# A change to a kernel

A Trainium2 kernel in raw Bass. Each change is traced through the code before it is run; then its result is given, and at the end why.

## The reference

~~~python
import numpy as np
import jax
import jax.numpy as jnp
def _softmax(x, axis=-1):
    return jax.nn.softmax(x, axis=axis)
def _gelu(x):
    return jax.nn.gelu(x, approximate=True)
def _silu(x):
    return jax.nn.silu(x)
def _sigmoid(x):
    return jax.nn.sigmoid(x)
def _layernorm(x, axis=-1, eps=1e-05):
    m = jnp.mean(x, axis=axis, keepdims=True)
    v = jnp.var(x, axis=axis, keepdims=True)
    return (x - m) / jnp.sqrt(v + eps)
def _scatter_add(tgt, idx, src, axis=0):
    return tgt.at[idx].add(src)
def _segment_sum(src, seg, n):
    return jax.ops.segment_sum(src, seg, n)
kernel_name = 'mk_rec_standalone_d1_rec_r8_242de6'
def setup_inputs(seed: int=0):
    np.random.seed(seed)
    _w = jnp.asarray
    def _rec_inputs():
        import jax
        import jax.numpy as jnp
        _rk = jax.random.key(seed)
        r_x = -0.000718957 + 1.00057 * jax.random.normal(jax.random.fold_in(_rk, 1), (512, 40, 32), jnp.float32)
        return r_x
    r_x = _rec_inputs()
    def _L0_rec_setup():
        import jax, jax.numpy as jnp
        import numpy as np
        B, F0, D = (256, 40, 32)
        LAYER0, LAYER1 = (128, 128)
        key = jax.random.key(seed)
        k1, k2, k3 = jax.random.split(key, 3)
        x = jax.random.normal(k1, (B, F0, D), dtype=jnp.float32)
        W0 = jax.random.normal(k2, (F0, F0, LAYER0), dtype=jnp.float32) * 0.05
        b0 = jnp.zeros((LAYER0,), dtype=jnp.float32)
        W1 = jax.random.normal(k3, (F0, LAYER0 // 2, LAYER1), dtype=jnp.float32) * 0.05
        b1 = jnp.zeros((LAYER1,), dtype=jnp.float32)
        return {'x': x, 'W0': W0, 'b0': b0, 'W1': W1, 'b1': b1}
    _L0_rec_all = _L0_rec_setup()
    _L0_rec_in = {k: v for k, v in _L0_rec_all.items() if k in ('W0', 'b0', 'W1', 'b1')}
    del _L0_rec_all
    return {'r_x': r_x, 'L0_rec_W0': _L0_rec_in['W0'], 'L0_rec_b0': _L0_rec_in['b0'], 'L0_rec_W1': _L0_rec_in['W1'], 'L0_rec_b1': _L0_rec_in['b1']}
def reference(r_x, L0_rec_W0, L0_rec_b0, L0_rec_W1, L0_rec_b1):
    import jax
    import jax.numpy as jnp
    def _L0_rec_ref(x, W0, b0, W1, b1):
        import jax, jax.numpy as jnp
        import numpy as np
        B, F0, D = (256, 40, 32)
        LAYER0, LAYER1 = (128, 128)
        h0 = jax.nn.relu(jnp.einsum('bid,bjd,ijs->bsd', x, x, W0) + b0[None, :, None])
        half = LAYER0 // 2
        next_hidden, direct0 = (h0[:, :half, :], h0[:, half:, :])
        direct1 = jax.nn.relu(jnp.einsum('bid,bjd,ijs->bsd', x, next_hidden, W1) + b1[None, :, None])
        result = jnp.concatenate([direct0, direct1], axis=1)
        return jnp.sum(result, axis=-1)
    y = _L0_rec_ref(r_x, L0_rec_W0, L0_rec_b0, L0_rec_W1, L0_rec_b1)
    return y
_drawn_inputs = setup_inputs
def setup_inputs(seed=0):
    import zlib
    import numpy as np
    out = dict(_drawn_inputs(seed))
    spreads = {'L0_rec_b0': (0.0, 0.312), 'L0_rec_b1': (0.0, 0.1)}
    factors = {}
    for name, (base, spread) in spreads.items():
        noise = np.random.default_rng([zlib.crc32(name.encode()), seed]).standard_normal(out[name].shape)
        drawn = base * np.exp(spread * noise) if base else spread * noise
        out[name] = jnp.asarray(drawn.astype(out[name].dtype))
    for name, factor in factors.items():
        out[name] = (out[name] * factor).astype(out[name].dtype)
    return out
~~~

## The kernel

This version passes the check below.

~~~python
from contextlib import ExitStack
import numpy as np
import concourse.bass as bass
from concourse import mybir
B, F, D = 512, 40, 32
S0, S1 = 128, 128
HALF = S0 // 2
N = B * D
NC = 512
CHUNKS = N // NC
BC = NC // D
XR = 2 * F
ROT = 128 // F
K0 = ROT * F
T0 = (F // 2 + 1) // ROT
K1 = 128
T1 = F * HALF // K1
T = T0 + T1
POOL, DVE, NATIVE = "pool", "dve", "native"
LAG = 6
RING = 3
BC_SLOTS, PROD_SLOTS, HI_SLOTS, LO_SLOTS = 3, 6, 14, 7
def _0(i, mode=DVE):
    return (0, tuple(t for t in (2 * i, 2 * i + 1) if t < T0), mode, 2 if i < 2 else 1)
def _1(i, mode=POOL):
    return (1, (2 * i, 2 * i + 1), mode, 0)
FULL = [_0(2), _1(0), _1(1), _0(3), _1(2), _1(3), _1(4), _1(5), _0(0), _1(6), _1(7), _0(1), _1(8), _1(9)]
PLACES = len(FULL)
def only(ahead, modes={}):
    return [p[:2] + (modes.get(p[3], p[2]), p[3]) if p[3] in ahead else None for p in FULL]
PHASES = {
    "pre": only((2,), {2: NATIVE}),
    "first": only((1, 2), {1: NATIVE}),
    "full": FULL,
    "late": only((0, 1)),
    "last": only((0,)),
}
PHASE_OF = {-2: "pre", -1: "first", CHUNKS - 2: "late", CHUNKS - 1: "last"}
WAYS = (POOL, DVE, NATIVE)
def phase_of(c):
    return PHASE_OF.get(c, "full") if isinstance(c, int) else "full"
def counted(phase, k, ways):
    return sum(p is not None and p[2] in ways for p in PHASES[phase][:k])
def done(c, k=PLACES, ways=WAYS):
    if isinstance(c, int):
        return sum(counted(phase_of(b), PLACES, ways) for b in range(-2, c)) + counted(phase_of(c), k, ways)
    before = counted("pre", PLACES, ways) + counted("first", PLACES, ways) + counted("full", k, ways)
    return counted("full", PLACES, ways) * c + before
def slot(u, k, slots):
    return ((1 + u) % RING * PLACES + k) % slots
def last_user(c, k, slots, ways):
    while True:
        k -= slots
        if k < 0:
            c, k = c - 1, k + PLACES
        if isinstance(c, int) and c < -2:
            return None
        pair = PHASES[phase_of(c)][k]
        if pair is not None and pair[2] in ways:
            return c, k, pair[2]
def rows_of(layer):
    return K1 if layer else K0
def sel_tables():
    sel = np.zeros((XR, T, 128), np.float32)
    for half in range(2):
        for t in range(T0):
            for p in range(K0):
                sel[2 * ((p // ROT + ROT * t + p % ROT) % F) + half, t, p] = 1
        for t in range(T1):
            for p in range(K1):
                sel[2 * (2 * t + p // HALF) + half, T0 + t, p] = 1
    p = np.arange(128)
    flags = np.stack([p % 2 == 1, p % ROT > 0, p % ROT < ROT - 1], 1).astype(np.float32)
    return sel, flags
def build(nc, xT, w0_ij, w0_ji, w1, b0, b1, sel_dram, flags_dram, yT):
    f32, f32r = mybir.dt.float32, mybir.dt.float32r
    ALU, ACT = mybir.AluOpType, mybir.ActivationFunctionType
    AX = mybir.AxisListType.X
    with ExitStack() as ctx:
        def sb(name, shape, dt=f32):
            return ctx.enter_context(nc.sbuf_tensor(name, shape, dt))
        def ps(name, shape):
            return ctx.enter_context(nc.psum_tensor(name, shape, f32))
        def sem(name):
            return ctx.enter_context(nc.semaphore(name))
        w = sb("w", [128, T, S0])
        w_hi = sb("w_hi", [128, T, S0], f32r)
        w_lo = sb("w_lo", [128, T, S0], f32r)
        sel = sb("sel", [XR, T, 128], f32r)
        flags = sb("flags", [128, 3])
        bias0 = sb("bias0", [128, 1])
        bias0h = sb("bias0h", [128, 1])
        bias1 = sb("bias1", [128, 1])
        x_rows = sb("x_rows", [XR, RING, NC])
        x_cut = sb("x_cut", [XR, NC], f32r)
        x_half = sb("x_half", [XR, RING, NC], f32r)
        x_left = sb("x_left", [128, RING, NC])
        h = sb("h", [128, RING, NC])
        direct0 = sb("direct0", [128, RING, NC])
        direct1 = sb("direct1", [128, RING, NC])
        prod = sb("prod", [128, PROD_SLOTS, 2, NC])
        prod_hi = sb("prod_hi", [128, HI_SLOTS, 2, NC], f32r)
        prod_lo = sb("prod_lo", [128, LO_SLOTS, 2, NC], f32r)
        y0 = sb("y0", [128, B])
        y1 = sb("y1", [128, B])
        flat = prod[:].rearrange("p s e n -> p (s e n)")
        sel_in = flat[:XR, :T * 128].rearrange("p (t s) -> p t s", s=128)
        w0_back = flat[:, T * 128:(T + T0) * 128].rearrange("p (t s) -> p t s", s=S0)
        bc = ps("bc", [128, BC_SLOTS, 2, NC])
        acc0 = ps("acc0", [128, NC])
        acc1 = ps("acc1", [128, NC])
        sel_loaded, w0_loaded, w1_loaded, bias_loaded = sem("sel_loaded"), sem("w0_loaded"), sem("w1_loaded"), sem("bias_loaded")
        x_rows_loaded = [sem(f"x_rows_loaded{i}") for i in range(RING)]
        x_left_loaded = [sem(f"x_left_loaded{i}") for i in range(RING)]
        sel_ready = sem("sel_ready")
        w0_summed, w0_hi_ready, w0_ready = sem("w0_summed"), sem("w0_hi_ready"), sem("w0_ready")
        w1_hi_ready, w1_ready = sem("w1_hi_ready"), sem("w1_ready")
        x_cut_ready = sem("x_cut_ready")
        x_half_ready = sem("x_half_ready")
        bc_ready = sem("bc_ready")
        prod_ready = sem("prod_ready")
        hi_ready = sem("hi_ready")
        pool_lo_ready = sem("pool_lo_ready")
        dve_lo_ready = sem("dve_lo_ready")
        pair_done = sem("pair_done")
        h_ready = sem("h_ready")
        direct0_ready = sem("direct0_ready")
        direct1_ready = sem("direct1_ready")
        y_ready = sem("y_ready")
        y_stored = sem("y_stored")
        block = ctx.enter_context(nc.Block())
        def turns(engine, turn):
            turn(-2, -3, 0)
            turn(-1, -2, 0)
            turn(0, -1, 0)
            loops = (CHUNKS - 3) // RING
            with engine.Fori(0, loops) as it:
                for u in range(RING):
                    turn(it * RING + (1 + u), u, it)
            for c in range(1 + RING * loops, CHUNKS):
                turn(c, (c - 1) % RING, (c - 1) // RING)
        def ring(u, ahead=0):
            return (1 + u + ahead) % RING
        def filling(u, it, ahead):
            return it + ((1 + u + ahead) // RING + 1)
        def has_layer0(c):
            return not isinstance(c, int) or -1 <= c < CHUNKS - 1
        def has_before(c):
            return not isinstance(c, int) or c >= 1
        def makes_x(c):
            return not isinstance(c, int) or -1 <= c < CHUNKS - 3
        def wait_halves_free(engine, c, k, slots):
            user = last_user(c, k, slots, (POOL, DVE))
            if user is not None:
                engine.wait_ge(pair_done, done(user[0], user[1] + 1))
        @block.sync
        def _(sp):
            def load_chunk(c, i):
                x_of = xT[:, bass.ds(c * NC, NC)].unsqueeze(1)
                sp.dma_start(x_rows[:, i, :], x_of.broadcast_to([F, 2, NC])).then_inc(x_rows_loaded[i], 16)
                sp.dma_start(x_left[:K0, i, :], x_of.broadcast_to([F, ROT, NC])).then_inc(x_left_loaded[i], 16)
            sp.dma_start(sel_in, sel_dram).then_inc(sel_loaded, 16)
            for c in range(RING):
                load_chunk(c, c)
            def refill(c, i):
                sp.wait_ge(x_half_ready, c - (RING - 1))
                sp.wait_ge(prod_ready, done(c - (RING + 1)))
                load_chunk(c, i)
            loops = (CHUNKS - RING - 1) // RING
            refill(RING, 0)
            with sp.Fori(0, loops) as it:
                for u in range(RING):
                    refill(it * RING + (RING + 1 + u), (1 + u) % RING)
            for c in range(RING + 1 + RING * loops, CHUNKS):
                refill(c, c % RING)
            sp.wait_ge(y_ready, 1)
            sp.dma_start(yT[:HALF, :], y0[HALF:, :]).then_inc(y_stored, 16)
            sp.dma_start(yT[HALF:, :], y1[:]).then_inc(y_stored, 16)
            sp.wait_ge(y_stored, 32)
        @block.gpsimd
        def _(pool):
            def halve(c, i):
                pool.wait_ge(x_cut_ready, c + 1)
                nc.gpsimd.tensor_tensor(x_half[:, i, :], x_rows[:, i, :], x_cut[:].bitcast(f32),
                                        ALU.subtract).then_inc(x_half_ready, 1)
            halve(0, 0)
            halve(1, 1)
            def turn(c, u, it):
                for k, pair in enumerate(PHASES[phase_of(c)]):
                    if pair is not None and pair[2] == POOL:
                        p, hi, lo = slot(u, k, PROD_SLOTS), slot(u, k, HI_SLOTS), slot(u, k, LO_SLOTS)
                        pool.wait_ge(hi_ready, done(c, k + 1, (POOL, DVE)))
                        wait_halves_free(pool, c, k, LO_SLOTS)
                        nc.gpsimd.tensor_tensor(prod_lo[:, lo], prod[:, p], prod_hi[:, hi].bitcast(f32),
                                                ALU.subtract).then_inc(pool_lo_ready, 1)
                    if k == X_AT and makes_x(c):
                        if has_before(c) or c == 0:
                            pool.wait_ge(bc_ready, done(c))
                        halve(c + 3, ring(u, 3))
            turns(pool, turn)
        @block.scalar
        def _(act):
            act.dma_start(w[:K0, :T0, :], w0_ij).then_inc(w0_loaded, 16)
            act.dma_start(w0_back[:K0], w0_ji).then_inc(w0_loaded, 16)
            act.dma_start(flags[:], flags_dram).then_inc(bias_loaded, 16)
            act.dma_start(bias0[:], b0).then_inc(bias_loaded, 16)
            act.dma_start(bias0h[:HALF], b0[:HALF]).then_inc(bias_loaded, 16)
            act.dma_start(bias0h[HALF:], b0[:HALF]).then_inc(bias_loaded, 16)
            act.dma_start(bias1[:], b1).then_inc(bias_loaded, 16)
            act.dma_start(w[:, T0:, :], w1).then_inc(w1_loaded, 16)
            def cut(c, i, times):
                act.wait_ge(x_rows_loaded[i], times * 16)
                if not isinstance(c, int) or c > 0:
                    act.wait_ge(x_half_ready, c)
                nc.scalar.activation(x_cut[:], x_rows[:, i, :], ACT.Copy, scale=flags[:XR, 0:1]).then_inc(x_cut_ready, 1)
            act.wait_ge(bias_loaded, 80)
            cut(0, 0, 1)
            act.wait_ge(sel_loaded, 16)
            nc.scalar.copy(sel[:], sel_in).then_inc(sel_ready, 1)
            act.wait_ge(w0_summed, 1)
            nc.scalar.copy(w_hi[:K0, :T0, :], w[:K0, :T0, :]).then_inc(w0_hi_ready, 1)
            cut(1, 1, 1)
            def read_acc0(c, i, pairs):
                act.wait_ge(pair_done, pairs)
                nc.scalar.activation(h[:HALF, i, :], acc0[:HALF, :], ACT.Relu, bias=bias0h[:HALF])
                nc.scalar.activation(h[HALF:, i, :], acc0[:HALF, :], ACT.Relu, bias=bias0h[HALF:]).then_inc(h_ready, 1)
                nc.scalar.activation(direct0[HALF:, i, :], acc0[HALF:, :], ACT.Relu, bias=bias0[HALF:]).then_inc(direct0_ready, 1)
            def read_acc1(c, i):
                act.wait_ge(pair_done, done(c))
                nc.scalar.activation(direct1[:, i, :], acc1[:], ACT.Relu, bias=bias1[:]).then_inc(direct1_ready, 1)
            def turn(c, u, it):
                for k, pair in enumerate(PHASES[phase_of(c)]):
                    if pair is not None and pair[2] != NATIVE:
                        layer, tiles, mode, ahead = pair
                        rows, nt, hi = rows_of(layer), len(tiles), slot(u, k, HI_SLOTS)
                        act.wait_ge(prod_ready, done(c, k + 1))
                        wait_halves_free(act, c, k, HI_SLOTS)
                        of = bc[:rows, slot(u, k, BC_SLOTS), :nt, :] if mode == DVE else prod[:rows, slot(u, k, PROD_SLOTS), :nt, :]
                        nc.scalar.copy(prod_hi[:rows, hi, :nt, :], of).then_inc(hi_ready, 1)
                    if k == ACC1_AT and has_before(c):
                        read_acc1(c - 1, ring(u, -1))
                    if k == ACC0_AT and has_layer0(c):
                        read_acc0(c + 1, ring(u, 1), done(c, LAYER0_END))
                    if k == X_AT and makes_x(c):
                        cut(c + 3, ring(u, 3), filling(u, it, 3))
                if isinstance(c, int) and c == -1:
                    act.wait_ge(w1_loaded, 16)
                    nc.scalar.copy(w_hi[:, T0:, :], w[:, T0:, :]).then_inc(w1_hi_ready, 1)
                if isinstance(c, int) and c == CHUNKS - 1:
                    read_acc1(c, ring(u))
            turns(act, turn)
        @block.vector
        def _(dve):
            dve.wait_ge(w0_loaded, 32)
            dve.wait_ge(bias_loaded, 80)
            for t, flag in ((0, 1), (T0 - 1, 2)):
                nc.vector.scalar_tensor_tensor(w[:K0, t, :], w0_back[:K0, t, :], flags[:K0, flag:flag + 1],
                                               w[:K0, t, :], ALU.mult, ALU.add)
            nc.vector.tensor_tensor(w[:K0, 1:T0 - 1, :], w[:K0, 1:T0 - 1, :], w0_back[:K0, 1:T0 - 1, :],
                                    ALU.add).then_inc(w0_summed, 1)
            dve.wait_ge(w0_hi_ready, 1)
            nc.vector.tensor_tensor(w_lo[:K0, :T0, :], w[:K0, :T0, :], w_hi[:K0, :T0, :].bitcast(f32),
                                    ALU.subtract).then_inc(w0_ready, 1)
            def reduce0(c, i):
                dve.wait_ge(direct0_ready, c + 1)
                nc.vector.tensor_reduce(y0[HALF:, bass.ds(c * BC, BC)],
                                        direct0[HALF:, i, :].rearrange("p (b d) -> p b d", d=D), AX, ALU.add)
            def reduce1(c, i):
                dve.wait_ge(direct1_ready, c + 1)
                return nc.vector.tensor_reduce(y1[:, bass.ds(c * BC, BC)],
                                               direct1[:, i, :].rearrange("p (b d) -> p b d", d=D), AX, ALU.add)
            def low(c, u, k, tiles):
                nt, hi, lo = len(tiles), slot(u, k, HI_SLOTS), slot(u, k, LO_SLOTS)
                dve.wait_ge(hi_ready, done(c, k + 1, (POOL, DVE)))
                wait_halves_free(dve, c, k, LO_SLOTS)
                nc.vector.tensor_tensor(prod_lo[:K0, lo, :nt, :], bc[:K0, slot(u, k, BC_SLOTS), :nt, :],
                                        prod_hi[:K0, hi, :nt, :].bitcast(f32), ALU.subtract).then_inc(dve_lo_ready, 1)
            def turn(c, u, it):
                places = PHASES[phase_of(c)]
                owed = None
                for k, pair in enumerate(places):
                    if pair is not None:
                        layer, tiles, mode, ahead = pair
                        rows, nt, i = rows_of(layer), len(tiles), ring(u, ahead)
                        b, p = slot(u, k, BC_SLOTS), slot(u, k, PROD_SLOTS)
                        dve.wait_ge(bc_ready, done(c, k + 1))
                        if layer == 0 and tiles[0] == 0:
                            dve.wait_ge(x_left_loaded[i], filling(u, it, ahead) * 16)
                        if layer == 1 and tiles[0] == 0:
                            dve.wait_ge(h_ready, c + 1)
                        if mode != DVE:
                            user = last_user(c, k, PROD_SLOTS, (POOL, NATIVE))
                            if user is not None and user[2] == POOL:
                                dve.wait_ge(pool_lo_ready, done(user[0], user[1] + 1, (POOL,)))
                            elif user is not None:
                                dve.wait_ge(pair_done, done(user[0], user[1] + 1))
                        fixed = (h if layer else x_left)[:rows, i, :].unsqueeze(1).broadcast_to([rows, nt, NC])
                        to = bc[:rows, b, :nt, :] if mode == DVE else prod[:rows, p, :nt, :]
                        nc.vector.tensor_tensor(to, bc[:rows, b, :nt, :], fixed, ALU.mult).then_inc(prod_ready, 1)
                        if mode == DVE:
                            owed = k
                    if owed is not None and (owed < k or k + 1 == PLACES or places[k + 1] is None):
                        low(c, u, owed, places[owed][1])
                        owed = None
                    if k == REDUCE0_AT and has_layer0(c):
                        reduce0(c + 1, ring(u, 1))
                    if k == REDUCE1_AT and has_before(c):
                        reduce1(c - 1, ring(u, -1))
                if isinstance(c, int) and c == -1:
                    dve.wait_ge(w1_hi_ready, 1)
                    nc.vector.tensor_tensor(w_lo[:, T0:, :], w[:, T0:, :], w_hi[:, T0:, :].bitcast(f32),
                                            ALU.subtract).then_inc(w1_ready, 1)
                if isinstance(c, int) and c == CHUNKS - 1:
                    reduce1(c, ring(u)).then_inc(y_ready, 1)
            turns(dve, turn)
        @block.tensor
        def _(pe):
            def broadcast(c, u, k):
                pair = PHASES[phase_of(c)][k]
                if pair is None:
                    return
                layer, tiles, mode, ahead = pair
                i, b = ring(u, ahead), slot(u, k, BC_SLOTS)
                if layer == 0 and tiles[0] == 0:
                    pe.wait_ge(x_half_ready, c + ahead + 1)
                user = last_user(c, k, BC_SLOTS, WAYS)
                if user is not None and user[2] == DVE:
                    pe.wait_ge(dve_lo_ready, done(user[0], user[1] + 1, (DVE,)))
                elif user is not None:
                    pe.wait_ge(prod_ready, done(user[0], user[1] + 1))
                for e, t in enumerate(tiles):
                    last = nc.tensor.matmul(bc[:rows_of(layer), b, e, :], sel[:, layer * T0 + t, :rows_of(layer)],
                                            x_half[:, i, :], start=True, stop=True)
                last.then_inc(bc_ready, 1)
            def contract(c, u, k):
                pair = PHASES[phase_of(c)][k]
                if pair is None:
                    return
                layer, tiles, mode, ahead = pair
                rows, acc = rows_of(layer), acc1 if layer else acc0
                p, hi, lo = slot(u, k, PROD_SLOTS), slot(u, k, HI_SLOTS), slot(u, k, LO_SLOTS)
                first, final = tiles[0] == 0, tiles[-1] == (T1 if layer else T0) - 1
                if first and layer == 0:
                    if isinstance(c, int) and c == -2:
                        pe.wait_ge(w0_ready, 1)
                    else:
                        pe.wait_ge(direct0_ready, c + ahead)
                if first and layer == 1:
                    if isinstance(c, int) and c == 0:
                        pe.wait_ge(w1_ready, 1)
                    else:
                        pe.wait_ge(direct1_ready, c)
                if mode == NATIVE:
                    pe.wait_ge(prod_ready, done(c, k + 1))
                    for e, t in enumerate(tiles):
                        last = nc.tensor.matmul(acc[:], w[:rows, layer * T0 + t, :], prod[:rows, p, e, :],
                                                start=(first and e == 0), stop=(final and e == len(tiles) - 1))
                else:
                    pe.wait_ge(hi_ready, done(c, k + 1, (POOL, DVE)))
                    for e, t in enumerate(tiles):
                        nc.tensor.matmul(acc[:], w_hi[:rows, layer * T0 + t, :], prod_hi[:rows, hi, e, :],
                                         start=(first and e == 0), stop=False)
                        nc.tensor.matmul(acc[:], w_lo[:rows, layer * T0 + t, :], prod_hi[:rows, hi, e, :],
                                         start=False, stop=False)
                    lo_ready = pool_lo_ready if mode == POOL else dve_lo_ready
                    pe.wait_ge(lo_ready, done(c, k + 1, (mode,)))
                    for e, t in enumerate(tiles):
                        last = nc.tensor.matmul(acc[:], w_hi[:rows, layer * T0 + t, :], prod_lo[:rows, lo, e, :],
                                                start=False, stop=(final and e == len(tiles) - 1))
                last.then_inc(pair_done, 1)
            pe.wait_ge(sel_ready, 1)
            def turn(c, u, it):
                if isinstance(c, int) and c == -2:
                    for k in range(LAG):
                        broadcast(c, u, k)
                for k in range(PLACES):
                    if k + LAG < PLACES:
                        broadcast(c, u, k + LAG)
                    elif not isinstance(c, int) or c < CHUNKS - 1:
                        broadcast(c + 1, u + 1, k + LAG - PLACES)
                    contract(c, u, k)
            turns(pe, turn)
LAYER0_END = 1 + next(k for k, p in enumerate(FULL) if p[0] == 0 and p[1][-1] == T0 - 1)
ACC1_AT = 4
ACC0_AT = 8
REDUCE1_AT = 6
REDUCE0_AT = 10
X_AT = 11
def kernel(r_x, L0_rec_W0, L0_rec_b0, L0_rec_W1, L0_rec_b1):
    import concourse.bacc as bacc
    from concourse.bass_utils import run_bass_kernel_spmd
    f32 = mybir.dt.float32
    x, w0, w1 = np.asarray(r_x), np.asarray(L0_rec_W0), np.asarray(L0_rec_W1)
    p, q = np.ogrid[:K0, :T0]
    i = p // ROT + 0 * q
    j = (i + ROT * q + p % ROT) % F
    sel, flags = sel_tables()
    arrays = {
        "x_dram": np.ascontiguousarray(x.transpose(1, 0, 2).reshape(F, N)),
        "w0_ij_dram": np.ascontiguousarray(w0[i, j]),
        "w0_ji_dram": np.ascontiguousarray(w0[j, i]),
        "w1_dram": np.ascontiguousarray(w1.reshape(T1, K1, S1).transpose(1, 0, 2)),
        "b0_dram": np.asarray(L0_rec_b0).reshape(S0, 1),
        "b1_dram": np.asarray(L0_rec_b1).reshape(S1, 1),
        "sel_dram": sel,
        "flags_dram": flags,
    }
    nc = bacc.Bacc("TRN2", target_bir_lowering=False, num_devices=1)
    d = {k: nc.dram_tensor(k, v.shape, f32, kind="ExternalInput").ap() for k, v in arrays.items()}
    y = nc.dram_tensor("y_dram", (S0 - HALF + S1, B), f32, kind="ExternalOutput").ap()
    build(nc, d["x_dram"], d["w0_ij_dram"], d["w0_ji_dram"], d["w1_dram"], d["b0_dram"],
          d["b1_dram"], d["sel_dram"], d["flags_dram"], y)
    r = run_bass_kernel_spmd(nc, [arrays], core_ids=[0])
    return np.ascontiguousarray(r.results[0]["y_dram"].T)
~~~

## The check

Each version is built for the chip and then run in the instruction-level simulator with its race detector on. The run must end, and the outputs must be finite and agree with the reference within bounds. A version can fail by a data race, a semaphore race, a deadlock, NaN or inf, wrong values, a read of memory that it has not written, or a refusal by the build. The simulator fills memory that was never written with NaN and refuses most reads of bytes that still belong to an earlier tile. The race detector takes semaphore waits and drains, with what follows from them, as order. Queue order serves between TensorE's matmuls and transposes, except in the row-tile case below; on another engine it does not order a compute instruction's write after an earlier compute instruction's read, whatever the distance. It also counts as data races, when nothing orders them, two engines on one PSUM bank and 32-partition quadrant, reads included; two matmuls from different row tiles of one tiling mode into one bank and quadrant; and two Pool instructions in which different Q7 cores both read or both write the same 16 partitions, the cores being counted from each operand's start partition. A wait on an engine's compute instruction covers its earlier compute instructions. Most reads of SBUF or PSUM bytes last written under another tensor's name are refused, padding included.

## Change 1, to the kernel above

~~~diff
--- before.py
+++ after.py
@@ -17,25 +17,23 @@
 T1 = F * HALF // K1
 T = T0 + T1
 POOL, DVE, NATIVE = "pool", "dve", "native"
-LAG = 6
+LAG = 5
 RING = 3
 BC_SLOTS, PROD_SLOTS, HI_SLOTS, LO_SLOTS = 3, 6, 14, 7
 def _0(i, mode=DVE):
     return (0, tuple(t for t in (2 * i, 2 * i + 1) if t < T0), mode, 2 if i < 2 else 1)
 def _1(i, mode=POOL):
     return (1, (2 * i, 2 * i + 1), mode, 0)
-FULL = [_0(2), _1(0), _1(1), _0(3), _1(2), _1(3), _1(4), _1(5), _0(0), _1(6), _1(7), _0(1), _1(8), _1(9)]
+FULL = [_0(2), _1(0), _1(1), _0(3), _1(2), _1(3), _1(4), _1(5), _0(0), _1(6), _1(7), _0(1), _1(8), _1(9, NATIVE)]
 PLACES = len(FULL)
-def only(ahead, modes={}):
-    return [p[:2] + (modes.get(p[3], p[2]), p[3]) if p[3] in ahead else None for p in FULL]
+START = [_0(i, NATIVE)[:3] + (1,) for i in range(4)] + [_0(0), _0(1)]
 PHASES = {
-    "pre": only((2,), {2: NATIVE}),
-    "first": only((1, 2), {1: NATIVE}),
+    "first": [None] * (PLACES - len(START)) + START,
     "full": FULL,
-    "late": only((0, 1)),
-    "last": only((0,)),
+    "late": [p if p[3] < 2 else None for p in FULL],
+    "last": [p if p[3] < 1 else None for p in FULL],
 }
-PHASE_OF = {-2: "pre", -1: "first", CHUNKS - 2: "late", CHUNKS - 1: "last"}
+PHASE_OF = {-1: "first", CHUNKS - 2: "late", CHUNKS - 1: "last"}
 WAYS = (POOL, DVE, NATIVE)
 def phase_of(c):
     return PHASE_OF.get(c, "full") if isinstance(c, int) else "full"
@@ -43,8 +41,8 @@
     return sum(p is not None and p[2] in ways for p in PHASES[phase][:k])
 def done(c, k=PLACES, ways=WAYS):
     if isinstance(c, int):
-        return sum(counted(phase_of(b), PLACES, ways) for b in range(-2, c)) + counted(phase_of(c), k, ways)
-    before = counted("pre", PLACES, ways) + counted("first", PLACES, ways) + counted("full", k, ways)
+        return sum(counted(phase_of(b), PLACES, ways) for b in range(-1, c)) + counted(phase_of(c), k, ways)
+    before = counted("first", PLACES, ways) + counted("full", k, ways)
     return counted("full", PLACES, ways) * c + before
 def slot(u, k, slots):
     return ((1 + u) % RING * PLACES + k) % slots
@@ -53,7 +51,7 @@
         k -= slots
         if k < 0:
             c, k = c - 1, k + PLACES
-        if isinstance(c, int) and c < -2:
+        if isinstance(c, int) and c < -1:
             return None
         pair = PHASES[phase_of(c)][k]
         if pair is not None and pair[2] in ways:
@@ -72,7 +70,7 @@
     p = np.arange(128)
     flags = np.stack([p % 2 == 1, p % ROT > 0, p % ROT < ROT - 1], 1).astype(np.float32)
     return sel, flags
-def build(nc, xT, w0_ij, w0_ji, w1, b0, b1, sel_dram, flags_dram, yT):
+def build(nc, xT, w0_ij, w0_ji, w1, sel_dram, columns_dram, yT):
     f32, f32r = mybir.dt.float32, mybir.dt.float32r
     ALU, ACT = mybir.AluOpType, mybir.ActivationFunctionType
     AX = mybir.AxisListType.X
@@ -87,34 +85,36 @@
         w_hi = sb("w_hi", [128, T, S0], f32r)
         w_lo = sb("w_lo", [128, T, S0], f32r)
         sel = sb("sel", [XR, T, 128], f32r)
-        flags = sb("flags", [128, 3])
-        bias0 = sb("bias0", [128, 1])
-        bias0h = sb("bias0h", [128, 1])
-        bias1 = sb("bias1", [128, 1])
+        columns = sb("columns", [128, 6])
+        is_low, rotated, short = (columns[:, i:i + 1] for i in range(3))
+        bias0, bias0h, bias1 = (columns[:, i:i + 1] for i in range(3, 6))
         x_rows = sb("x_rows", [XR, RING, NC])
         x_cut = sb("x_cut", [XR, NC], f32r)
         x_half = sb("x_half", [XR, RING, NC], f32r)
         x_left = sb("x_left", [128, RING, NC])
-        h = sb("h", [128, RING, NC])
-        direct0 = sb("direct0", [128, RING, NC])
-        direct1 = sb("direct1", [128, RING, NC])
+        outputs = sb("outputs", [128, 3, RING, NC])
+        h = outputs[:, 0]
+        direct0 = outputs[:, 1]
+        direct1 = outputs[:, 2]
         prod = sb("prod", [128, PROD_SLOTS, 2, NC])
         prod_hi = sb("prod_hi", [128, HI_SLOTS, 2, NC], f32r)
         prod_lo = sb("prod_lo", [128, LO_SLOTS, 2, NC], f32r)
         y0 = sb("y0", [128, B])
         y1 = sb("y1", [128, B])
-        flat = prod[:].rearrange("p s e n -> p (s e n)")
+        flat = outputs[:].rearrange("p o i n -> p (o i n)")
         sel_in = flat[:XR, :T * 128].rearrange("p (t s) -> p t s", s=128)
         w0_back = flat[:, T * 128:(T + T0) * 128].rearrange("p (t s) -> p t s", s=S0)
         bc = ps("bc", [128, BC_SLOTS, 2, NC])
         acc0 = ps("acc0", [128, NC])
         acc1 = ps("acc1", [128, NC])
-        sel_loaded, w0_loaded, w1_loaded, bias_loaded = sem("sel_loaded"), sem("w0_loaded"), sem("w1_loaded"), sem("bias_loaded")
+        columns_loaded, sel0_loaded, sel1_loaded = sem("columns_loaded"), sem("sel0_loaded"), sem("sel1_loaded")
+        w0_loaded, w1_loaded = sem("w0_loaded"), sem("w1_loaded")
         x_rows_loaded = [sem(f"x_rows_loaded{i}") for i in range(RING)]
         x_left_loaded = [sem(f"x_left_loaded{i}") for i in range(RING)]
         sel_ready = sem("sel_ready")
-        w0_summed, w0_hi_ready, w0_ready = sem("w0_summed"), sem("w0_hi_ready"), sem("w0_ready")
-        w1_hi_ready, w1_ready = sem("w1_hi_ready"), sem("w1_ready")
+        w0_summed = sem("w0_summed")
+        w_hi_ready = sem("w_hi_ready")
+        w_lo_ready = sem("w_lo_ready")
         x_cut_ready = sem("x_cut_ready")
         x_half_ready = sem("x_half_ready")
         bc_ready = sem("bc_ready")
@@ -130,7 +130,6 @@
         y_stored = sem("y_stored")
         block = ctx.enter_context(nc.Block())
         def turns(engine, turn):
-            turn(-2, -3, 0)
             turn(-1, -2, 0)
             turn(0, -1, 0)
             loops = (CHUNKS - 3) // RING
@@ -145,6 +144,11 @@
             return it + ((1 + u + ahead) // RING + 1)
         def has_layer0(c):
             return not isinstance(c, int) or -1 <= c < CHUNKS - 1
+        def layer0_end(c):
+            return 1 + max(k for k, p in enumerate(PHASES[phase_of(c)])
+                           if p is not None and p[0] == 0 and p[3] == 1)
+        def at(c, place):
+            return PLACES - 1 if isinstance(c, int) and c == -1 else place
         def has_before(c):
             return not isinstance(c, int) or c >= 1
         def makes_x(c):
@@ -159,9 +163,12 @@
                 x_of = xT[:, bass.ds(c * NC, NC)].unsqueeze(1)
                 sp.dma_start(x_rows[:, i, :], x_of.broadcast_to([F, 2, NC])).then_inc(x_rows_loaded[i], 16)
                 sp.dma_start(x_left[:K0, i, :], x_of.broadcast_to([F, ROT, NC])).then_inc(x_left_loaded[i], 16)
-            sp.dma_start(sel_in, sel_dram).then_inc(sel_loaded, 16)
-            for c in range(RING):
-                load_chunk(c, c)
+            sp.dma_start(columns[:], columns_dram).then_inc(columns_loaded, 16)
+            load_chunk(0, 0)
+            sp.dma_start(sel_in[:, :T0, :], sel_dram[:, :T0, :]).then_inc(sel0_loaded, 16)
+            load_chunk(1, 1)
+            sp.dma_start(sel_in[:, T0:, :], sel_dram[:, T0:, :]).then_inc(sel1_loaded, 16)
+            load_chunk(2, 2)
             def refill(c, i):
                 sp.wait_ge(x_half_ready, c - (RING - 1))
                 sp.wait_ge(prod_ready, done(c - (RING + 1)))
@@ -184,7 +191,13 @@
                 nc.gpsimd.tensor_tensor(x_half[:, i, :], x_rows[:, i, :], x_cut[:].bitcast(f32),
                                         ALU.subtract).then_inc(x_half_ready, 1)
             halve(0, 0)
+            pool.wait_ge(w_hi_ready, 1)
+            nc.gpsimd.tensor_tensor(w_lo[:K0, :T0, :], w[:K0, :T0, :], w_hi[:K0, :T0, :].bitcast(f32),
+                                    ALU.subtract).then_inc(w_lo_ready, 1)
             halve(1, 1)
+            pool.wait_ge(w_hi_ready, 2)
+            nc.gpsimd.tensor_tensor(w_lo[:, T0:, :], w[:, T0:, :], w_hi[:, T0:, :].bitcast(f32),
+                                    ALU.subtract).then_inc(w_lo_ready, 1)
             def turn(c, u, it):
                 for k, pair in enumerate(PHASES[phase_of(c)]):
                     if pair is not None and pair[2] == POOL:
@@ -202,24 +215,23 @@
         def _(act):
             act.dma_start(w[:K0, :T0, :], w0_ij).then_inc(w0_loaded, 16)
             act.dma_start(w0_back[:K0], w0_ji).then_inc(w0_loaded, 16)
-            act.dma_start(flags[:], flags_dram).then_inc(bias_loaded, 16)
-            act.dma_start(bias0[:], b0).then_inc(bias_loaded, 16)
-            act.dma_start(bias0h[:HALF], b0[:HALF]).then_inc(bias_loaded, 16)
-            act.dma_start(bias0h[HALF:], b0[:HALF]).then_inc(bias_loaded, 16)
-            act.dma_start(bias1[:], b1).then_inc(bias_loaded, 16)
             act.dma_start(w[:, T0:, :], w1).then_inc(w1_loaded, 16)
             def cut(c, i, times):
                 act.wait_ge(x_rows_loaded[i], times * 16)
                 if not isinstance(c, int) or c > 0:
                     act.wait_ge(x_half_ready, c)
-                nc.scalar.activation(x_cut[:], x_rows[:, i, :], ACT.Copy, scale=flags[:XR, 0:1]).then_inc(x_cut_ready, 1)
-            act.wait_ge(bias_loaded, 80)
+                nc.scalar.activation(x_cut[:], x_rows[:, i, :], ACT.Copy, scale=is_low[:XR]).then_inc(x_cut_ready, 1)
+            act.wait_ge(columns_loaded, 16)
             cut(0, 0, 1)
-            act.wait_ge(sel_loaded, 16)
-            nc.scalar.copy(sel[:], sel_in).then_inc(sel_ready, 1)
+            act.wait_ge(sel0_loaded, 16)
+            nc.scalar.copy(sel[:, :T0, :], sel_in[:, :T0, :]).then_inc(sel_ready, 1)
             act.wait_ge(w0_summed, 1)
-            nc.scalar.copy(w_hi[:K0, :T0, :], w[:K0, :T0, :]).then_inc(w0_hi_ready, 1)
+            nc.scalar.copy(w_hi[:K0, :T0, :], w[:K0, :T0, :]).then_inc(w_hi_ready, 1)
             cut(1, 1, 1)
+            act.wait_ge(sel1_loaded, 16)
+            nc.scalar.copy(sel[:, T0:, :], sel_in[:, T0:, :]).then_inc(sel_ready, 1)
+            act.wait_ge(w1_loaded, 16)
+            nc.scalar.copy(w_hi[:, T0:, :], w[:, T0:, :]).then_inc(w_hi_ready, 1)
             def read_acc0(c, i, pairs):
                 act.wait_ge(pair_done, pairs)
                 nc.scalar.activation(h[:HALF, i, :], acc0[:HALF, :], ACT.Relu, bias=bias0h[:HALF])
@@ -227,7 +239,7 @@
                 nc.scalar.activation(direct0[HALF:, i, :], acc0[HALF:, :], ACT.Relu, bias=bias0[HALF:]).then_inc(direct0_ready, 1)
             def read_acc1(c, i):
                 act.wait_ge(pair_done, done(c))
-                nc.scalar.activation(direct1[:, i, :], acc1[:], ACT.Relu, bias=bias1[:]).then_inc(direct1_ready, 1)
+                nc.scalar.activation(direct1[:, i, :], acc1[:], ACT.Relu, bias=bias1).then_inc(direct1_ready, 1)
             def turn(c, u, it):
                 for k, pair in enumerate(PHASES[phase_of(c)]):
                     if pair is not None and pair[2] != NATIVE:
@@ -239,28 +251,23 @@
                         nc.scalar.copy(prod_hi[:rows, hi, :nt, :], of).then_inc(hi_ready, 1)
                     if k == ACC1_AT and has_before(c):
                         read_acc1(c - 1, ring(u, -1))
-                    if k == ACC0_AT and has_layer0(c):
-                        read_acc0(c + 1, ring(u, 1), done(c, LAYER0_END))
+                    if k == at(c, ACC0_AT) and has_layer0(c):
+                        read_acc0(c + 1, ring(u, 1), done(c, layer0_end(c)))
                     if k == X_AT and makes_x(c):
                         cut(c + 3, ring(u, 3), filling(u, it, 3))
-                if isinstance(c, int) and c == -1:
-                    act.wait_ge(w1_loaded, 16)
-                    nc.scalar.copy(w_hi[:, T0:, :], w[:, T0:, :]).then_inc(w1_hi_ready, 1)
                 if isinstance(c, int) and c == CHUNKS - 1:
                     read_acc1(c, ring(u))
             turns(act, turn)
         @block.vector
         def _(dve):
             dve.wait_ge(w0_loaded, 32)
-            dve.wait_ge(bias_loaded, 80)
-            for t, flag in ((0, 1), (T0 - 1, 2)):
-                nc.vector.scalar_tensor_tensor(w[:K0, t, :], w0_back[:K0, t, :], flags[:K0, flag:flag + 1],
+            dve.wait_ge(columns_loaded, 16)
+            for t, flag in ((0, rotated), (T0 - 1, short)):
+                nc.vector.scalar_tensor_tensor(w[:K0, t, :], w0_back[:K0, t, :], flag[:K0],
                                                w[:K0, t, :], ALU.mult, ALU.add)
             nc.vector.tensor_tensor(w[:K0, 1:T0 - 1, :], w[:K0, 1:T0 - 1, :], w0_back[:K0, 1:T0 - 1, :],
                                     ALU.add).then_inc(w0_summed, 1)
-            dve.wait_ge(w0_hi_ready, 1)
-            nc.vector.tensor_tensor(w_lo[:K0, :T0, :], w[:K0, :T0, :], w_hi[:K0, :T0, :].bitcast(f32),
-                                    ALU.subtract).then_inc(w0_ready, 1)
+            dve.wait_ge(w0_summed, 1)
             def reduce0(c, i):
                 dve.wait_ge(direct0_ready, c + 1)
                 nc.vector.tensor_reduce(y0[HALF:, bass.ds(c * BC, BC)],
@@ -302,14 +309,10 @@
                     if owed is not None and (owed < k or k + 1 == PLACES or places[k + 1] is None):
                         low(c, u, owed, places[owed][1])
                         owed = None
-                    if k == REDUCE0_AT and has_layer0(c):
+                    if k == at(c, REDUCE0_AT) and has_layer0(c):
                         reduce0(c + 1, ring(u, 1))
                     if k == REDUCE1_AT and has_before(c):
                         reduce1(c - 1, ring(u, -1))
-                if isinstance(c, int) and c == -1:
-                    dve.wait_ge(w1_hi_ready, 1)
-                    nc.vector.tensor_tensor(w_lo[:, T0:, :], w[:, T0:, :], w_hi[:, T0:, :].bitcast(f32),
-                                            ALU.subtract).then_inc(w1_ready, 1)
                 if isinstance(c, int) and c == CHUNKS - 1:
                     reduce1(c, ring(u)).then_inc(y_ready, 1)
             turns(dve, turn)
@@ -323,6 +326,8 @@
                 i, b = ring(u, ahead), slot(u, k, BC_SLOTS)
                 if layer == 0 and tiles[0] == 0:
                     pe.wait_ge(x_half_ready, c + ahead + 1)
+                if isinstance(c, int) and c == 0 and layer == 1 and tiles[0] == 0:
+                    pe.wait_ge(sel_ready, 2)
                 user = last_user(c, k, BC_SLOTS, WAYS)
                 if user is not None and user[2] == DVE:
                     pe.wait_ge(dve_lo_ready, done(user[0], user[1] + 1, (DVE,)))
@@ -341,13 +346,15 @@
                 p, hi, lo = slot(u, k, PROD_SLOTS), slot(u, k, HI_SLOTS), slot(u, k, LO_SLOTS)
                 first, final = tiles[0] == 0, tiles[-1] == (T1 if layer else T0) - 1
                 if first and layer == 0:
-                    if isinstance(c, int) and c == -2:
-                        pe.wait_ge(w0_ready, 1)
+                    if isinstance(c, int) and c + ahead == 0:
+                        pe.wait_ge(w0_summed, 1)
                     else:
                         pe.wait_ge(direct0_ready, c + ahead)
+                    if isinstance(c, int) and c + ahead == 1:
+                        pe.wait_ge(w_lo_ready, 1)
                 if first and layer == 1:
                     if isinstance(c, int) and c == 0:
-                        pe.wait_ge(w1_ready, 1)
+                        pe.wait_ge(w_lo_ready, 2)
                     else:
                         pe.wait_ge(direct1_ready, c)
                 if mode == NATIVE:
@@ -370,17 +377,16 @@
                 last.then_inc(pair_done, 1)
             pe.wait_ge(sel_ready, 1)
             def turn(c, u, it):
-                if isinstance(c, int) and c == -2:
-                    for k in range(LAG):
-                        broadcast(c, u, k)
-                for k in range(PLACES):
+                start = PLACES - len(START) if isinstance(c, int) and c == -1 else 0
+                for k in range(start, start + LAG if start else 0):
+                    broadcast(c, u, k)
+                for k in range(start, PLACES):
                     if k + LAG < PLACES:
                         broadcast(c, u, k + LAG)
                     elif not isinstance(c, int) or c < CHUNKS - 1:
                         broadcast(c + 1, u + 1, k + LAG - PLACES)
                     contract(c, u, k)
             turns(pe, turn)
-LAYER0_END = 1 + next(k for k, p in enumerate(FULL) if p[0] == 0 and p[1][-1] == T0 - 1)
 ACC1_AT = 4
 ACC0_AT = 8
 REDUCE1_AT = 6
@@ -395,20 +401,19 @@
     i = p // ROT + 0 * q
     j = (i + ROT * q + p % ROT) % F
     sel, flags = sel_tables()
+    b0, b1 = np.asarray(L0_rec_b0), np.asarray(L0_rec_b1)
     arrays = {
         "x_dram": np.ascontiguousarray(x.transpose(1, 0, 2).reshape(F, N)),
         "w0_ij_dram": np.ascontiguousarray(w0[i, j]),
         "w0_ji_dram": np.ascontiguousarray(w0[j, i]),
         "w1_dram": np.ascontiguousarray(w1.reshape(T1, K1, S1).transpose(1, 0, 2)),
-        "b0_dram": np.asarray(L0_rec_b0).reshape(S0, 1),
-        "b1_dram": np.asarray(L0_rec_b1).reshape(S1, 1),
         "sel_dram": sel,
-        "flags_dram": flags,
+        "columns_dram": np.concatenate([flags, np.stack([b0, np.tile(b0[:HALF], 2), b1], 1)], 1),
     }
     nc = bacc.Bacc("TRN2", target_bir_lowering=False, num_devices=1)
     d = {k: nc.dram_tensor(k, v.shape, f32, kind="ExternalInput").ap() for k, v in arrays.items()}
     y = nc.dram_tensor("y_dram", (S0 - HALF + S1, B), f32, kind="ExternalOutput").ap()
-    build(nc, d["x_dram"], d["w0_ij_dram"], d["w0_ji_dram"], d["w1_dram"], d["b0_dram"],
-          d["b1_dram"], d["sel_dram"], d["flags_dram"], y)
+    build(nc, d["x_dram"], d["w0_ij_dram"], d["w0_ji_dram"], d["w1_dram"], d["sel_dram"],
+          d["columns_dram"], y)
     r = run_bass_kernel_spmd(nc, [arrays], core_ids=[0])
     return np.ascontiguousarray(r.results[0]["y_dram"].T)
~~~

### Trace

1. The diff, in order.
   - Constants: `LAG` 6→5, `_1(9, NATIVE)` at place 13, "pre" dropped, "first" becomes eight `None` then `START` (six places), `PHASE_OF` loses -2.
   - `done`, `last_user`: counting starts at c = -1.
   - `build` signature: one `columns` tensor replaces `flags` and the three biases.
   - `outputs` [128,3,RING,NC] holds h, direct0 and direct1; `sel_in` and `w0_back` alias it instead of `prod`.
   - Semaphores: `sel0_loaded`/`sel1_loaded`, `columns_loaded`, `w_hi_ready`, `w_lo_ready`.
   - `turns` starts at -1; `layer0_end` and `at` are added.
   - SP: the selector table loads in two parts.
   - Pool: both `w_lo` subtractions move here.
   - ACT: `sel` and `w_hi` copies move before the turns; `read_acc0` uses `at`.
   - DVE: its `w_lo` work goes; `reduce0` uses `at`.
   - PE: new waits on `sel_ready` 2, `w0_summed`, `w_lo_ready`; turn -1 starts at place 8.
   - Host: arrays merged.

2. Sizes. ROT = 3, K0 = 120, T0 = 7, T1 = 20, T = 27, CHUNKS = 32. `sel_in` uses columns 0..3455 of `flat`, `w0_back` 3456..4351, and `outputs` has 4608. The bytes stay under one tensor name. It fits.

3. Aliasing order. Does the first ACT write of h and direct0 (chunk 0, columns 0..511 and 1536..2047) follow ACT's own reads of `sel_in`? Queue order does not serve. ACT waits `pair_done` >= done(-1,12) = 4, set by contract(-1,11). PE has by then waited `sel_ready` 2 in broadcast(0,·,1), issued at turn -1, k = 10. Both copies are therefore ordered first. For direct1, `w0_back` is read by DVE before `w0_summed`, on which ACT waits. This closes.

4. Prep order. Pool's `w_lo` reads `w` and `w_hi` after `w_hi_ready`; ACT raised that after `w0_summed` or `w1_loaded`. Operands are SBUF only and start at partition 0. `halve(1)` needs `x_cut_ready` 2, and ACT's `cut(1)` needs only `x_half_ready` 1. No cycle here. The native contracts of chunk 0 read `w` after `w0_summed`; the native place 13 reads layer 1 `w` after `w_lo_ready` 2, which follows `w1_loaded`.

5. Turn -1 on PE, u = -2, base 28. Places 8..11 are NATIVE, chunk 0, tiles (0,1),(2,3),(4,5),(6,). Places 12 and 13 are `_0(0)`, `_0(1)`, mode DVE, ahead 2, chunk 1. Bank slots `(28+k)%3`: 8→0, 9→1, 10→2, 11→0, 12→1, 13→2. PE issues broadcasts 8..12, then at k = 8 broadcast 13 and contract 8. Broadcasts 11, 12, 13 wait on `prod_ready` 1, 2, 3, which DVE's native products supply: prod slots 0..3 are fresh, so `last_user` gives None. This runs.

6. Turn -1 on DVE. Is each DVE place followed by its `low`? The flush is `if owed is not None and (owed < k or k + 1 == PLACES or places[k + 1] is None)`.
   - k = 12: `owed = 12`. 12 < 12 is false, 13 == 14 is false, `places[13]` is not None. No flush.
   - k = 13: the product is issued and `owed = k` sets 13, overwriting 12. The flush then holds by `k + 1 == PLACES` and issues `low` for 13 only.

   The low half of place 12 is never issued. In "full", DVE places are 0, 3, 8, 11, never adjacent, so the overwrite appears only with `START`. "late" and "last" do not make DVE places adjacent either.

7. What the missing increment does. `dve_lo_ready` reaches 1 after `low(13)`, where the code counts on 2. `low(13)` itself waits `hi_ready` 2; ACT copies places 12 and 13 after `prod_ready` 5 and 6, all attainable.
   - PE k = 9: broadcast(0,0), user place 11 NATIVE, waits `prod_ready` 4. Passes.
   - PE k = 10: broadcast(0,1), user place 12 DVE, waits `dve_lo_ready` >= done(-1,13,(DVE,)) = 1. Passes, after `low(13)`; the ACT read of bank slot 1 is ordered through `hi_ready` 2, so there is no bank race.
   - PE k = 11: `k + LAG - PLACES` = 2, so broadcast(0,2). `last_user(0, 2, 3)` gives k = -1 → (-1, 13), DVE. The wait is `dve_lo_ready` >= done(-1,14,(DVE,)) = 2. The value is 1.

8. Can another increment arrive? The next `low` on DVE is place 0 of chunk 0, in turn 0. Before it, still in turn -1 at k = 13, DVE reaches `if k == at(c, REDUCE0_AT) and has_layer0(c)`: `at(-1, 10)` = 13 and `has_layer0(-1)` holds. `reduce0(0)` waits `direct0_ready` >= 1. Only ACT's `read_acc0(0)` raises that, after `pair_done` >= done(-1, 12) = 4. The fourth `pair_done` comes from contract(-1, 11), which PE issues after the broadcast(0,2) of the same trip.

   PE waits for DVE, DVE for ACT, ACT for PE. The cycle is closed on every schedule.

9. Would something earlier trip? Contract 12 would read an unwritten `prod_lo` slot ((28+12)%7 = 5), but PE never gets past the wait at k = 11. Contracts 8, 9 and 10 read `w` and `prod` on 120 rows, all written. `x_cut` rewrites wait on `x_half_ready`. SP's refill of slot 0 waits `prod_ready` done(-1) = 6, after the last layer 0 product on chunk 0. No race shows on the way.

10. Remaining places. `last_user` for LO slots at place 6 skips the native (c-1,13) and lands on (c-1,6), which is right. The prod user of place 5 is (c-1,13), waited through `pair_done`; contract(c-1,13) needs only DVE's earlier product. `refill`, `filling` and the symbolic `done` (first + full·c) agree with starting at -1.

11. Forecast. The certain fault is the overwritten `owed` for the adjacent DVE places 12 and 13. Its first effect is the wait for `dve_lo_ready` 2 before contract(-1,11), against DVE's wait in `reduce0(0)`. The uninitialised `prod_lo` read lies behind that and should not be reached. The run is expected to stop in a deadlock in turn -1.

Verdict before the run: it deadlocks (chance of passing: 2 in 100).

### Result

The version deadlocked.

~~~text
DeadlockException: Deadlock detected!
simulate(): machine quiescent with 32 timeline(s) still parked — deadlock:
  core 0 I-1062: parked on SemWait { wait: SyncWait { sync_type: semaphore, id: 124, ant_name: Some("direct0_ready"), wait_mode: sem_ge_imm, wait_value: Some(1), wait_reg: None }, receive_overhead_ns: 7 }
  core 0 I-143: parked on SemWait { wait: SyncWait { sync_type: semaphore, id: 119, ant_name: Some("hi_ready"), wait_mode: sem_ge_imm, wait_value: Some(4), wait_reg: None }, receive_overhead_ns: 35 }
  core 0 I-1763: parked on SemWait { wait: SyncWait { sync_type: semaphore, id: 121, ant_name: Some("dve_lo_ready"), wait_mode: sem_ge_imm, wait_value: Some(2), wait_reg: None }, receive_overhead_ns: 29 }
[cut]
~~~

## Trying a fix

Steps 6 to 8 found this: `owed = k` drops place 12. The printed waits, `dve_lo_ready` 2 and `direct0_ready` 1, are step 8's PE and DVE. `hi_ready` 4 equals Pool's `done(0, 2, (POOL, DVE))`. The message is cut. A repair must issue the pending low half before replacing `owed`.

~~~diff
--- before.py
+++ after.py
@@ -306,4 +306,6 @@
                         nc.vector.tensor_tensor(to, bc[:rows, b, :nt, :], fixed, ALU.mult).then_inc(prod_ready, 1)
                         if mode == DVE:
+                            if owed is not None:
+                                low(c, u, owed, places[owed][1])
                             owed = k
                     if owed is not None and (owed < k or k + 1 == PLACES or places[k + 1] is None):
~~~

In turn -1 the low half of place 12 now follows the product of place 13, then that of place 13, so `dve_lo_ready` reaches 1 and 2 in the order that PE counts. Both wait only for ACT copies that need no later contract. Elsewhere no two DVE places are adjacent, so nothing changes. The remaining risk is a fault in turn 0 or later, above all the native place 13, whose slot and counts agree on a recount. Chance of passing: 89 in 100.

The patched version passed the check.

The pass confirms steps 6 to 8 and the forecast: with both low halves issued the run ends, no later fault shows, and the native place 13 holds. The patched version was not run on a chip. The patch cures the fault, adds no order beyond what the count needs, and gives up nothing of the change. The flush condition, made to hold before an adjacent DVE place too, was another place to mend.

## Why change 1 failed

The rule that decides the case is in the code: `done` counts one low half for each DVE place, so each such place has to issue one `low`. The single variable `owed` can hold one place at a time. Before change 1 no two DVE places were adjacent in any phase, and that alone protected it.

A chip would hang too (not run): the Trainium skill on debugging hangs names unsatisfiable semaphore waits.

The trace in hindsight. The forecast was right, and steps 6 to 8 decided it.

Step 10 is false in "contract(c-1,13) needs only DVE's earlier product". PE must first pass broadcast(c, 4), which waits for `prod_ready` through place (c, 1), and contract(c-1, 12), a POOL place that waits for `hi_ready` and `pool_lo_ready`. The patched version shows no cycle there. The two users that step 10 names hold from turn 1 on: in turn 0 place (-1, 13) is a DVE place, so `last_user` gives (-1, 13) for the LO slot of place 6 and None for the prod slot of place 5. Step 8's "place 0 of chunk 0, in turn 0" is place 0 of turn 0, which works on chunk 1; its wait is not affected. Step 1 is inexact in "`sel` and `w_hi` copies move before the turns": the `sel` copy and the layer 0 `w_hi` copy already stood there, and only the layer 1 `w_hi` copy moves. Step 4's "needs only `x_half_ready` 1" leaves out `x_rows_loaded[1]` and the `w_hi` copy ahead of `cut(1)` on ACT, which waits for `w0_summed`; neither closes a cycle.

The second fault of step 9, the unwritten `prod_lo` slot 5, has the same cause; the patched version issues `low` for place 12, so it is gone. Its pass also settles, for the checker, the aliasing and `w_lo` doubts of steps 3 and 4.

To carry over. When a new schedule puts two entries of one kind side by side, check whether code that holds one deferred item in a single variable issues the first before overwriting it. Then compare the increments really issued with the count that the waits assume.
